# A change to a kernel

A Trainium2 kernel in raw Bass. Each change is traced through the code before it is run; then its result is given, and at the end why.

## The inputs

From the reference program:

~~~python
kernel_name = 'mk_flamingo_gated_d2_seqx_r4_b24d50'
~~~

The reference program's inputs, by name, type and shape:

~~~text
x: float32 [8, 112, 1024]
ctx_4096: float32 [8, 375, 1024]
g_xattn: float32 [2]
g_ffn: float32 [2]
L0_xattn_Wq: float32 [1024, 4096]
L0_xattn_Wk: float32 [1024, 1024]
L0_xattn_Wv: float32 [1024, 1024]
L0_xattn_Wo: float32 [4096, 1024]
L0_xattn_q_norm_w: float32 [128]
L0_xattn_k_norm_w: float32 [128]
L0_ffn_weight: float32 [1024, 1024]
L1_xattn_Wq: float32 [1536, 1024]
L1_xattn_Wk: float32 [384, 1024]
L1_xattn_Wv: float32 [384, 1024]
L1_xattn_Wo: float32 [1024, 1536]
L1_ffn_A: float32 [8, 16, 1024]
L1_ffn_B: float32 [8, 1024, 16]
L1_ffn_Wr: float32 [8, 1024]
L1_ffn_br: float32 [8]
~~~

## The kernel

This version passes the check below. Parts that the changes do not touch are left out, as marked.

~~~python
from collections import namedtuple
from contextlib import ExitStack
import math
import numpy as np
import concourse.bass as bass
from concourse import mybir
F32 = mybir.dt.float32
F32R = mybir.dt.float32r
ACT = mybir.ActivationFunctionType
ALU = mybir.AluOpType
AX = mybir.AxisListType
BATCH, QLEN, HID = 8, 112, 1024
CTX = 375
# ... lines 14 to 16 left out
P = 128
TT = TOKENS // P
KS = HID // P
CT = 3
CR = CTX // CT
# ... lines 22 to 24 left out
BANK = 512
# ... lines 26 to 35 left out
    for _ in program:
# ... lines 37 to 46 left out
def flamingo(nc, x, ctx4096, g_xattn, g_ffn, wq0, wk0, wv0, wo0, qw0, kw0, wffn0,
# ... lines 48 to 50 left out
    def sem(name):
        in_use.append(nc.alloc_semaphore(name=name))
# ... lines 53 to 61 left out
    def dram(name, shape, dt=F32):
        return nc.dram_tensor(name, shape, dt, kind="Internal").ap()
# ... lines 64 to 72 left out
    with stack:
        ident = sb(stack, "ident", [P, P])
# ... lines 75 to 80 left out
        def first_layer():
            D, CW = L0.d, L0.cw
            NX = (BATCH * CTX + P - 1) // P
            NT = NX + TT
            NP = (NT + 1) // 2
            NQ = L0.kvh
            NJ = 7
            HK = KS // 2
# ... lines 89 to 95 left out
            xin = at("p0_xin", [P, 2, HID], F32, X0 + 16384)
# ... lines 97 to 104 left out
            xf = [at("p0_xf0", [P, 2, KS, P], F32, R2 + 40960), at("p0_xf1", [P, 2, KS, P], F32, X0 + 16384)]
# ... lines 106 to 123 left out
            xb, tb = pb[5:7], pb[7]
            qy, qt = pb[5:7], [pb[7], pb[4]]
            c_loaded, c_made, gated = sem("c_loaded"), sem("c_made"), sem("gated")
            xin_loaded, xf_loaded, v_stored, q_stored = ([sem(f"p0_{n}{p}") for p in range(2)] for n in ("xl", "xfl", "vst", "qst"))
            raw_loaded, bg_loaded, bg_stored = ([sem(f"p0_{n}{r}") for r in range(4)] for n in ("rawl", "bgl", "bgs"))
            quad_loaded = [sem(f"p0_quad{r}") for r in range(4)]
            ws_loaded = [sem(f"p0_wsl{j}") for j in range(NJ)]
            bg_summed, padded, xt_stored, k_stored = sem("p0_bgsum"), sem("p0_pad"), sem("p0_xtst"), sem("p0_kst")
            w_sum_dve, w_sum_pool, w_hi, w_lo_dve, w_lo_pool = (sem(f"p0_{n}") for n in ("wsumd", "wsump", "whi", "wlod", "wlop"))
            x_turned, x_copied, x_summed, x_hi, x_lo, x_lo_pool = (sem(f"p0_{n}") for n in ("xturn", "xcopy", "xsum", "xhi", "xlo", "xlop"))
            y_done, c_set, c_add = (sem(f"p0_{n}") for n in ("ydone", "cset", "cadd"))
            squared, summed, rooted, inverted, normed = (sem(f"p0_{n}") for n in ("sq_s", "sum_s", "root_s", "inv_s", "norm_s"))
            k_turned, k_staged = sem("p0_kturn"), sem("p0_kstaged")
            l_stats, l_mv, l_sd, l_rstd, l_shift, l_done = (sem(f"p0_{n}") for n in ("lst", "lmv", "lsd", "lrstd", "lshift", "ldone"))
            xq_loaded = [sem(f"p0_xql{i}") for i in range(4)]
            xq_hi, xq_lo = sem("p0_xqhi"), sem("p0_xqlo")
            q_ready, q_normed, q_turned, q_staged = (sem(f"p0_{n}") for n in ("qready", "qnorm", "qturn", "qstaged"))
# ... lines 141 to 147 stand in the diff
            ALONE = {1: ((0, 0), (0, 1), ALU.add), 2: (0, 0), 3: (0, 0), 6: (0, 1)}
            W_SUM = {2: ((0, 0), (1, 1), ALU.add), 3: ((0, 1), (1, 1), ALU.subtract), 4: ((1, 0), (0, 0), ALU.subtract),
                     5: ((0, 0), (0, 1), ALU.add), 6: ((1, 0), (1, 1), ALU.add)}
            W_PLAIN = {0: (0, 0), 1: (1, 1)}
# ... lines 152 to 177 stand in the diff
                    for p in range(NP):
                        yield from pair(w, p)
            def pair(w, p):
                nw, np = (w, p + 1) if p + 1 < NP else (w + 1, 0)
                js = list(steps(p))
                slots = {j: [] for j in js}
                after = {j: js[min(m + 1, len(js) - 1)] for m, j in enumerate(js)}
                if nw < 2:
# ... lines 186 to 192 stand in the diff
                        slots[after[at_j]].append(("XL", nw, np, i))
# ... lines 194 to 200 stand in the diff
                            slots[j + 1].insert(0, ("M", p, c))
                        slots[6].append(("K", p, 1))
                        slots[6].append(("N", p, 0))
                    else:
                        slots[3].insert(0, ("N", p, 1))
# ... lines 206 to 241 stand in the diff
            assert all(y_at[e] == n for e, n in made.items())
            sum_at = {e[1:]: n for n, e in enumerate(e for e in order if e[0] == "XH" and summing(e[2], e[3]))}
            low_dve = {e[1:]: n for n, e in enumerate(e for e in order if e[0] == "XL" and e[3] not in (3, 4))}
            low_pool = {e[1:]: n for n, e in enumerate(e for e in order if e[0] == "XL" and e[3] in (3, 4))}
            turn_at = {e[1:]: n for n, e in enumerate(e for e in order if e[0] == "X")}
            norm_at = {e[1:]: n for n, e in enumerate(e for e in order if e[0] == "N")}
            key_at = {e[1:]: n for n, e in enumerate(e for e in order if e[0] == "K")}
            lat_at = {e[1]: n for n, e in enumerate(e for e in order if e[0] == "L")}
            set_by, add_by = {}, {}
            for e in order:
                if e[0] == "E":
                    w, p, j = e[1:]
# ... lines 254 to 263 stand in the diff
                if j in (3, 4):
                    eng.wait_ge(x_lo_pool, low_pool[w, p, j] + 1)
                else:
                    eng.wait_ge(x_lo, low_dve[w, p, j] + 1)
            def wait_pair(eng, w, p):
                for j in steps(p)[-1], 4 if late(p) else 3:
                    wait_x(eng, w, p, j)
            def sum_w(eng, signal, j):
                a, b, op = W_SUM[j]
                eng.wait_ge(quad_loaded[QUAD[a]], 16)
                eng.wait_ge(quad_loaded[QUAD[b]], 16)
                for k in range(HK):
                    eng.tensor_tensor(wr[j][:, 1, k, :], quads[QUAD[a]][:, k, :], quads[QUAD[b]][:, k, :], op).then_inc(signal, 1)
            def low_x(eng, signal, w, p, j):
                n = made[w, p, j]
                eng.wait_ge(x_hi, n + 1)
                if summing(p, j):
                    src = xr[:, n % 10, 1, :, :]
                else:
                    t, h = x_of(p, j)
                    src = xf[0 if w == 0 else p % 2][:, t, HK * h:HK * h + HK, :]
                eng.tensor_tensor(xs[:, n % 10, 1, :, :], src, f32(xs[:, n % 10, 0, :, :]), ALU.subtract).then_inc(signal, 1)
            def previous(w, p, back):
                p -= back
                return (w, p) if p >= 0 else (w - 1, p + NP) if w else None
# ... lines 289 to 295 stand in the diff
                eng.wait_ge(w_lo_pool, m * HK // 2)
            def wait_slab(eng, s):
                if s % 2:
                    eng.wait_ge(w_lo_pool, N_WK // 2 + s // 2 + 1)
                else:
                    eng.wait_ge(w_lo_dve, N_WK + N_WK // 2 + s // 2 + 1)
            def slab(s):
                return raw[:, s // 2 % 4, s % 2, :]
# ... lines 304 to 314 stand in the diff
                t = i - NX
                return kl_d[c * G:(c + 1) * G, :, t * P:(t + 1) * P].rearrange("g d s -> d g s")
            def v_target(i, c):
                cols = slice(c * CW, (c + 1) * CW)
                if i < NX:
                    return v_d[i * P:i * P + rows(i), cols]
                return vl_d[(i - NX) * P:(i - NX + 1) * P, cols]
            def v_stored_by(p):
                return 16 * sum(4 if late(m) else 2 for m in range(p % 2, p + 1, 2))
            class Room:
                @staticmethod
                def stored(sp):
                    sp.wait_ge(k_stored, 16 * N_KEY)
                    sp.wait_ge(v_stored[0], v_stored_by(NP - 2))
                    sp.wait_ge(v_stored[1], v_stored_by(NP - 1))
# ... lines 330 to 339 left out
                def room(pool):
                    pool.wait_ge(q_ready, 1)
                    pool.wait_ge(k_stored, 16 * N_KEY)
# ... lines 343 to 365 left out
            with nc.Block() as block:
                @block.sync
                def _(sp):
                    def load_x(i):
                        if i >= 2:
                            sp.wait_ge(x_turned, tiles_by(i - 2))
                        if i == NX - 1:
                            sp.wait_ge(padded, 2)
                        src = ctx_rows[i * P:i * P + rows(i), :] if i < NX else x_rows[(i - NX) * P:(i - NX + 1) * P, :]
                        sp.dma_start(xin[0:rows(i), i % 2, :], src).then_inc(xin_loaded[i % 2], 16)
                    def load_xf(p):
                        if p >= 2:
                            wait_pair(sp, 1, p - 2)
                        else:
                            wait_pair(sp, 0, NP - 1)
# ... lines 381 to 387 stand in the diff
                            for j in (0, 1):
# ... lines 389 to 393 left out
                    def load_sum(m):
                        j, k = B_SUMS[m]
                        if m < 4:
                            sp.wait_ge(w_lo_dve, N_WK)
                        else:
                            sp.wait_ge(bg_stored[m % 4], 16 * (m // 4))
                        for o, (h, c) in enumerate(W_SUM[j][0:2]):
                            sp.dma_start(raw[:, m % 4, o, :], wv0[h * BANK + k * P:h * BANK + (k + 1) * P, c * CW:(c + 1) * CW]).then_inc(bg_loaded[m % 4], 16)
                    def store_sum(m):
                        j, k = B_SUMS[m]
# ... lines 404 to 413 stand in the diff
                    sp.dma_start(kw[:], kw0.rearrange("(n a) -> n a", a=1)).then_inc(c_loaded, 16)
                    sp.dma_start(brb[:], br1.rearrange("(a n) -> a n", a=1).broadcast_to([P, 8])).then_inc(c_loaded, 16)
# ... lines 416 to 429 stand in the diff
                            sp.wait_ge(k_staged, key_at[p, c] + 1)
# ... lines 431 to 439 left out
                        elif e[0] == "E" and e[1] == 1 and e[3] >= 3:
# ... lines 441 to 445 left out
                        if e[0] == "E" and e[1:] == (0, 12, 6):
                            for r in range(4):
                                sp.wait_ge(bg_stored[r], 16 * (len(B_SUMS) // 4))
# ... lines 449 to 455 stand in the diff
                        if e[0] == "XH" and e[1] == 1 and e[3] == steps(e[2])[0]:
# ... lines 457 to 460 left out
                            elif p + 1 < NP:
                                load_xf(p + 1)
# ... lines 463 to 474 stand in the diff
                        q, t = n // TT, T_ORDER[n % TT]
# ... lines 476 to 492 left out
                    for i in range(3):
                        sp.dma_start(xc_raw[:, i, 1, :, :], xT_d[i]).then_inc(xc_loaded[i], 16)
                @block.gpsimd
                def _(pool):
                    pool.memset(ident[:], 0.0).then_inc(c_made, 1)
# ... lines 498 to 500 left out
                    pool.affine_select(out=ident[:], in_=ident[:], compare_op=ALU.not_equal, fill=1.0,
                                       base=0, pattern=[[-1, P]], channel_multiplier=1).then_inc(c_made, 1)
                    def cut(s):
                        w, k = slab_to(s)
# ... lines 505 to 511 stand in the diff
                        elif e[0] == "XH" and summing(*e[2:]):
# ... lines 513 to 515 left out
                            if w == 0:
                                pool.wait_ge(x_copied, max(turn_at[p, q] for q in range(4 if late(p) else 2)
                                                           if x_turn_tile(q, not late(p)) in (a, b)) + 1)
                            else:
                                pool.wait_ge(xf_loaded[p % 2], 16 * (p // 2) + 16)
                            if n >= 10:
                                pool.wait_ge(y_done, n - 9)
                            src = xf[0 if w == 0 else p % 2]
                            pool.tensor_tensor(xr[:, n % 10, 1, :, :], src[:, a[0], HK * a[1]:HK * a[1] + HK, :],
                                               src[:, b[0], HK * b[1]:HK * b[1] + HK, :], op).then_inc(x_summed, 1)
                        elif e[0] == "B":
                            m = e[1] - 2
# ... lines 528 to 531 left out
                        elif e[0] == "WV":
                            j, m = e[1], V_ORDER.index(e[1])
# ... lines 534 to 540 stand in the diff
                            pool.memset(xin[64:P, (NX - 1) % 2, :], 0.0).then_inc(padded, 1)
                            pool.wait_ge(padded, 2)
                        elif e[0] == "WQ" and e[1] % 2:
# ... lines 544 to 546 left out
                    finish(att.gpsimd(pool))
                @block.tensor
# ... lines 549 to 564 stand in the diff
                        wait_x(pe, w, p, j)
                        back = previous(w, p, 1)
                        alone = not late(p)
                        if back is not None:
# ... lines 569 to 574 left out
                            else:
                                last_j = ends[{5: 3, 6: 4}.get(j, j)]
                                src = (pw, pp, last_j) if (pw, pp, last_j) in add_by else (pw, pp, 3)
                                pe.wait_ge(c_add, add_by[src])
                        if not alone and j == 5:
                            pe.wait_ge(c_add, add_by[w, p, 3])
# ... lines 581 to 589 stand in the diff
                        last.then_inc(y_done, 1)
                    def turn_k(p, c):
# ... lines 592 to 596 left out
                        for g in range(G):
                            last = pe.transpose(tb[:, g * P:g * P + r], cb[0:r, p % 2, c, g * D:(g + 1) * D], ident[0:r, 0:r])
                        last.then_inc(k_turned, 1)
                    def q_product(n):
                        q, t = n // TT, T_ORDER[n % TT]
                        if q == 0:
                            pe.wait_ge(xq_lo, n + 1)
                        if n == 0:
                            pe.wait_ge(k_staged, N_KEY)
                            pe.wait_ge(c_add, N_ADD)
                            pe.wait_ge(x_copied, len(turn_at))
# ... lines 608 to 610 left out
                        for k in range(KS):
                            if n % TT == 0:
                                wait_slab(pe, q * KS + k)
                            last = product(pe, qy[n % 2][:], xq[:, t, 0, k, :], xq[:, t, 1, k, :],
                                           w[:, 0, k, :], w[:, 1, k, :], k == 0, k == KS - 1)
                        last.then_inc(q_ready, 1)
                    def turn_q(n):
# ... lines 618 to 620 left out
                        for g in range(G):
                            last = pe.transpose(qt[n % 2][:, g * P:(g + 1) * P], qn[:, n % 2, g * D:(g + 1) * D], ident[:])
                        last.then_inc(q_turned, 1)
# ... lines 624 to 643 left out
                def _(act):
                    def copy_x(p, q):
                        t, h = x_turn_tile(q, not late(p))
                        n = turn_at[p, q]
                        act.wait_ge(x_turned, n + 1)
                        if p:
                            wait_pair(act, 0, p - 1)
                            act.wait_ge(xt_stored, 16 * p)
                        act.activation(xf[0][:, t, HK * h:HK * h + HK, :], xb[n % 2][:].rearrange("p (m s) -> p m s", m=HK), ACT.Copy).then_inc(x_copied, 1)
                    def high_x(w, p, j):
                        n = made[w, p, j]
                        if n >= 10:
                            act.wait_ge(y_done, n - 9)
                        if summing(p, j):
                            act.wait_ge(x_summed, sum_at[w, p, j] + 1)
                            src = xr[:, n % 10, 1, :, :]
                        else:
                            t, h = x_of(p, j)
                            if w == 0:
                                act.wait_ge(x_copied, max(turn_at[p, q] for q in range(4 if late(p) else 2) if x_turn_tile(q, not late(p)) == (t, h)) + 1)
                            else:
                                act.wait_ge(xf_loaded[p % 2], 16 * (p // 2) + 16)
                            src = xf[0 if w == 0 else p % 2][:, t, HK * h:HK * h + HK, :]
                        act.activation(xs[:, n % 10, 0, :, :], src, ACT.Copy).then_inc(x_hi, 1)
                    def take(w, p, j):
                        if j >= 2:
                            return
                        act.wait_ge(y_done, y_at[w, p, j] + 1)
                        past = previous(w, p, 2)
                        for c, s in (((2, 1.0), (3, -1.0)) if j == 0 else ((1, 1.0), (0, -1.0))):
                            if past is not None:
                                pw, pp = past
                                if pw == 0:
                                    if (pp, c) in key_at:
                                        act.wait_ge(k_turned, key_at[pp, c] + 1)
                                else:
                                    act.wait_ge(v_stored[pp % 2], v_stored_by(pp))
                            elif w == 0 and p == 1:
# ... lines 682 to 689 stand in the diff
                        r = rows(quarter(c, p)[0])
                        act.wait_ge(c_add, add_by[0, p, {1: 3, 2: 4, 3: 5, 0: 6}[c]])
# ... lines 692 to 699 left out
                    def put_k(p, c):
                        r, n = rows(quarter(c, p)[0]), key_at[p, c]
                        act.wait_ge(k_turned, n + 1)
# ... lines 703 to 717 left out
                    def cut_w(s):
                        w, k = slab_to(s)
                        act.wait_ge(raw_loaded[s // 2 % 4], 16 * (s // 8) + 16)
                        if k == 0:
                            q = s // KS
                            if q == 0:
                                act.wait_ge(y_done, y_at[1, NP - 1, 1] + 1)
                            elif q == 1:
                                act.wait_ge(y_done, N_Y)
                            else:
                                act.wait_ge(q_ready, TT * (q - 1))
                        act.activation(w[:, 0, k, :], slab(s), ACT.Copy).then_inc(w_hi, 1)
# ... lines 730 to 740 left out
                    def put_q(n):
                        p = n % 2
                        act.wait_ge(q_turned, n + 1)
# ... lines 744 to 750 stand in the diff
                            copy_x(*e[1:])
                        elif e[0] == "XH":
                            high_x(*e[1:])
                        elif e[0] == "WK":
# ... lines 755 to 769 stand in the diff
                            act.wait_ge(c_loaded, 80)
# ... lines 771 to 773 left out
                        elif e[0] == "E":
# ... lines 775 to 777 left out
                        elif e[0] == "M":
                            root(*e[1:])
                        elif e[0] == "K":
# ... lines 781 to 806 left out
                def _(dve):
                    def take(w, p, j):
                        if not adds(p, j):
                            return
                        dve.wait_ge(y_done, y_at[w, p, j] + 1)
# ... lines 812 to 817 left out
                    def total(p, c):
# ... lines 819 to 823 left out
                        dve.tensor_reduce(inv[0:r, n % 4, :], sq[0:r, :].rearrange("p (g d) -> p g d", g=G), AX.X, ALU.add).then_inc(summed, 1)
# ... lines 825 to 832 left out
                    def layer_norm(t):
# ... lines 834 to 837 left out
                        dve.wait_ge(xin_loaded[i % 2], 16 * (i // 2) + 16)
                        for h in range(2):
                            dve.bn_stats(stats[:, p, h, :], xin[:, i % 2, h * BANK:(h + 1) * BANK]).then_inc(l_stats, 1)
# ... lines 841 to 850 left out
                    def cut_w(s):
                        w, k = slab_to(s)
                        dve.wait_ge(w_hi, 2 * N_WK + s + 1)
                        dve.tensor_tensor(w[:, 1, k, :], slab(s), f32(w[:, 0, k, :]), ALU.subtract).then_inc(w_lo_dve, 1)
# ... lines 855 to 858 left out
                    def norm_q(n):
# ... lines 860 to 863 left out
                        dve.tensor_reduce(q_inv[:, p, :], q_sq[:].rearrange("p (g d) -> p g d", g=G), AX.X, ALU.add).then_inc(summed, 1)
# ... lines 865 to 871 left out
                                          q_inv[:, p, :].unsqueeze(2).broadcast_to([P, G, D]), ALU.mult).then_inc(q_normed, 1)
# ... lines 873 to 883 stand in the diff
                            j, m = e[1], V_ORDER.index(e[1])
                            for k in range(0, HK, 2):
                                dve.wait_ge(w_hi, N_WK + HK * m + k + 1)
                                dve.tensor_tensor(ws[j][:, 1, k, :], raw_of(j, k), f32(ws[j][:, 0, k, :]), ALU.subtract).then_inc(w_lo_dve, 1)
                        elif e == ("K", 0, 1):
                            dve.wait_ge(c_loaded, 80)
                            dve.tensor_scalar(qw[:], qw[:], L0.scale, None, ALU.mult).then_inc(gated, 1)
                        elif e[0] == "E":
# ... lines 892 to 894 left out
                        elif e[0] == "M":
# ... lines 896 to 918 left out
        def attend(n, L, wo, x_sb, place, banks, ready, source=None, tail_count=4):
            D, U, NB = L.d, L.units, BATCH
# ... lines 921 to 924 left out
            NG = L.kvh
            NK = G * D // P
            NS = 2 * NK
            PIECES = 2 * TT
            RAW = 2
# ... lines 930 to 965 left out
            w_hi = [place(f"whi{i}", [P, NK, BANK], F32R) for i in range(3)]
# ... lines 967 to 980 left out
            qk_loaded, v_loaded, r_loaded, r_stored = ([sem(f"{tag}_{w}{p}") for p in range(2)] for w in ("qkl", "vl", "rl", "rst"))
            raw_loaded = [sem(f"{tag}_rawl{r}") for r in range(RAW)]
            q_hi, k_hi, q_cut, k_cut, v_hi, v_cut = (sem(f"{tag}_{w}") for w in ("qhi", "khi", "qcut", "kcut", "vhi", "vcut"))
# ... lines 984 to 1101 left out
            def tensor(pe):
# ... lines 1103 to 1111 left out
                def turn(u, x):
# ... lines 1113 to 1117 left out
                    for h in range(G):
                        last = pe.transpose(tb[x % 2][0:r, h * QLEN:(h + 1) * QLEN], pr[:, p, h, x * CR:x * CR + r], ident[0:QLEN, 0:QLEN])
# ... lines 1120 to 1134 left out
                def project_piece(q, bank):
# ... lines 1136 to 1139 left out
                    for k in range(NK):
                        last = product(pe, bank[:], oh[g % 2][:, k, t * P:(t + 1) * P], ol[g % 2][:, k, t * P:(t + 1) * P],
# ... lines 1142 to 1158 left out
                def turn_slab(u):
                    if flip and u % NB in SLAB_AT:
# ... lines 1161 to 1167 left out
                        for m in range(G):
                            last = pe.transpose(y[:, m * P:(m + 1) * P], raw[:, w % RAW, m * P:(m + 1) * P], ident[:])
# ... lines 1170 to 1203 left out
                first = PIECES * (NG - 1)
# ... lines 1205 to 1280 left out
            def vector(dve):
# ... lines 1282 to 1360 left out
                first = PIECES * (NG - 1)
# ... lines 1362 to 1366 left out
        def second_layer():
            L, D, CW = L1, L1.d, L1.cw
            NX = (BATCH * CTX + P - 1) // P
# ... lines 1370 to 1403 left out
            NW = EX + ER
# ... lines 1405 to 1425 left out
            w_turned, w_hi, w_lo = (sem(f"mid_{n}") for n in ("wturn", "whi", "wlo"))
# ... lines 1427 to 1537 left out
            order = list(events())
# ... lines 1539 to 1577 left out
            NG = NF + 3
# ... lines 1579 to 1583 left out
            xb, ub, db = at_banks[3:5], at_banks[5:7], at_banks[1:3]
# ... lines 1585 to 1600 left out
            with nc.Block() as block:
                @block.sync
                def _(sp):
# ... lines 1604 to 1659 left out
                def _(pool):
# ... lines 1661 to 1667 left out
                def _(pe):
                    def turn_w(s):
# ... lines 1670 to 1674 left out
                        for m in range(FS):
                            last = pe.transpose(tb[s % 2][:, m * P:(m + 1) * P], w1_raw[:, c, m, k * P:(k + 1) * P], ident[:])
                        last.then_inc(w_turned, 1)
                    def keys(i):
# ... lines 1679 to 1682 left out
                        for k in range(KS):
                            if i == 0:
                                pe.wait_ge(w_lo, k + 1)
                            last = product(pe, kb[0:r, 0:CW], xc[:, p, 0, k, 0:r], xc[:, p, 1, k, 0:r],
                                           w1[:, 0, 0, k, :], w1[:, 0, 1, k, :], k == 0, k == KS - 1)
                        last.then_inc(k_done, 1)
                    def values(i):
# ... lines 1690 to 1695 left out
                        for k in range(KS):
                            if i == 0:
                                pe.wait_ge(w_lo, KS + k + 1)
                            last = product(pe, vb[0:r, 0:CW], x_hi[:, k, 0:r], x_lo[:, k, 0:r],
                                           w1[:, 1, 0, k, :], w1[:, 1, 1, k, :], k == 0, k == KS - 1)
                        last.then_inc(v_done, 1)
                    def turn_keys(i):
# ... lines 1703 to 1706 left out
                        for m in range(G):
                            last = pe.transpose(bb[0:D, m * P:m * P + r], yn[0:r, i % 2, m * D:(m + 1) * D], ident[0:r, 0:r])
                        last.then_inc(b_done, 1)
                    def turn_x(n):
# ... lines 1711 to 1714 left out
                        for q in range(2):
                            if n:
                                pe.wait_ge(t_lo, 2 * n - 1 + q)
                            for m in range(G):
                                k = G * q + m
                                last = pe.transpose(tb[q][:, m * P:(m + 1) * P], xn[:, n % 2, k * P:(k + 1) * P], ident[:])
                            last.then_inc(t_done, 1)
                    def forward(t, h):
# ... lines 1723 to 1729 left out
                        for k in range(KS):
                            last = product(pe, fb[h][:], xt[:, t % 2, 0, k, :], xt[:, t % 2, 1, k, :],
                                           wf_hi[:, k, cols], wf_lo[:, k, cols], k == 0, k == KS - 1)
                        last.then_inc(f_done, 1)
                    def turn_q(f):
                        pe.wait_ge(q_loaded[f % 2], 16 * (f // 2) + (16 * EX if f == NG - 1 else 16))
                        for q in range(2):
# ... lines 1737 to 1741 left out
                            for m in range(G):
                                k = G * q + m
                                last = pe.transpose(tb[q][:, m * P:m * P + r], rows_q[0:r, f % 2, k * P:(k + 1) * P], ident[0:r, 0:r])
                            last.then_inc(q_turned, 1)
                    def columns(f, g):
# ... lines 1747 to 1759 left out
                        for k in range(KS):
                            last = product(pe, ob[n % 4][:, 0:width(g)].rearrange("p (t n) -> p t n", n=P), s_hi[:, k, :], s_lo[:, k, :],
# ... lines 1762 to 1784 left out
                    for e in tail():
# ... lines 1786 to 1789 left out
                        elif e[0] == "T":
                            pe.wait_ge(n_done, t + 1)
                            for q in range(2):
                                if t:
                                    pe.wait_ge(x_lo, 2 * t - 1 + q)
                                for m in range(G):
                                    k = G * q + m
                                    last = pe.transpose(xb[q][:, m * P:(m + 1) * P], ln_x[:, p, k * P:(k + 1) * P], ident[:])
# ... lines 1798 to 2080 left out
        xT_d = dram("xT0_d", ((BATCH * CTX + P - 1) // P + TT, P, KS, P))
# ... lines 2082 to 2091 left out
def kernel(**inputs):
# ... lines 2093 to 2098 left out
    for name in _INS:
        a = _np.ascontiguousarray(inputs[name])
        arrays[f"in_{name}_dram"] = a
        args.append(nc.dram_tensor(f"in_{name}_dram", a.shape, _mybir.dt.from_np(a.dtype), kind="ExternalInput").ap())
    args.append(nc.dram_tensor("out_0_dram", (BATCH, QLEN, HID), _mybir.dt.float32, kind="ExternalOutput").ap())
# ... lines 2104 to 2106 left out
~~~

## The check

Each version is built for the chip and then run in the instruction-level simulator with its race detector on. The run must end, and the outputs must be finite and agree with the reference within bounds. A version can fail by a data race, a semaphore race, a deadlock, NaN or inf, wrong values, a read of memory that it has not written, or a refusal by the build. The simulator fills memory that was never written with NaN and refuses most reads of bytes that still belong to an earlier tile.

## Change 1, to the kernel above

~~~diff
--- before.py
+++ after.py
@@ -141,7 +141,13 @@
             def rows(i):
                 return BATCH * CTX - (NX - 1) * P if i == NX - 1 else P
             def steps(p):
-                return range(NJ) if 2 * p + 1 < NT else (1, 2, 3, 6)
+                return range(NJ) if p else (1, 2, 3, 6)
+            def first(p):
+                return 2 * p - 1 if p else 0
+            def tile_of(p, t):
+                return first(p) + t
+            def pair_of(i):
+                return (i + 1) // 2
             X_SUM = {0: ((1, 0), (1, 1), ALU.add), 1: ((0, 0), (0, 1), ALU.add), 2: ((0, 0), (1, 1), ALU.add),
                      5: ((1, 0), (0, 0), ALU.subtract), 6: ((0, 1), (1, 1), ALU.subtract)}
             X_PLAIN = {3: (0, 0), 4: (1, 1)}
@@ -152,26 +158,27 @@
             QUAD = {(0, 0): 0, (1, 1): 1, (0, 1): 2, (1, 0): 3}
             ADDS = {2: (0, 3), 3: (1, 3), 4: (2, 0), 5: (3,), 6: (0,)}
             def x_of(p, j):
-                if 2 * p + 1 < NT:
+                if p:
                     return X_SUM.get(j) or X_PLAIN[j]
                 return ALONE[j]
             def summing(p, j):
                 return len(x_of(p, j)) == 3
             def adds(p, j):
-                return [c for c in ADDS.get(j, ()) if 2 * p + 1 < NT or c < 2]
+                return [c for c in ADDS.get(j, ()) if p or c < 2]
             def sets(p, j):
                 return [c for c, s in ((2, 1.0), (3, -1.0))] if j == 0 else [1, 0]
             def late(p):
-                return 2 * p + 1 < NT
+                return p > 0
             def events():
-                for j in range(NJ):
-                    if 2 <= j + 1 < NJ:
-                        yield ("WS", j + 1)
+                yield ("X", 0, 0)
+                yield ("X", 0, 1)
+                for m in range(4):
+                    j = W_ORDER[m]
+                    yield ("WS", W_ORDER[m + 1])
+                    if m == 3:
+                        yield ("WS", W_ORDER[5])
                     for k in range(HK):
                         yield ("WK", j, k)
-                    if j == 0:
-                        for q in range(4):
-                            yield ("X", 0, q)
                     yield ("XH", 0, 0, j)
                     yield ("XL", 0, 0, j)
                 for w in range(2):
@@ -186,7 +193,9 @@
                     for m, i in enumerate(steps(np)):
                         at_j = (0, 1, 2, 3, 4, 5, 6)[m]
                         if len(js) < NJ:
-                            at_j = js[min(m // 2, 3)]
+                            at_j = js[(m + 1) // 2]
+                        elif np == 0:
+                            at_j = (3, 4, 5, 6)[m]
                         elif w == 0 and nw == 0:
                             at_j = (1, 2, 3, 3, 4, 4, 5)[m] + (2 * np >= NX)
                         slots[at_j].append(("XH", nw, np, i))
@@ -194,7 +203,7 @@
                 if w == 0:
                     if nw == 0:
                         for q in range(4 if late(np) else 2):
-                            slots[q // 2 + (2 * np >= NX)].insert(q % 2, ("X", np, q))
+                            slots[js[q // 2 + (2 * np >= NX)]].insert(q % 2, ("X", np, q))
                     if late(p):
                         for j, c in ((3, 1), (4, 2), (5, 3)):
                             slots[j].insert(0, ("N", p, c))
@@ -206,36 +215,41 @@
                         slots[6].insert(0, ("M", p, 1))
                         slots[6].append(("N", p, 0))
                     if p:
-                        slots[js[0]] = [("M", p - 1, 0), ("K", p - 1, 2)] + slots[js[0]]
-                        slots[js[1]] = [("K", p - 1, 3)] + slots[js[1]]
-                        slots[js[2]] = [("K", p - 1, 0)] + slots[js[2]]
+                        slots[0] = [("M", p - 1, 0)] + ([("K", p - 1, 2)] if late(p - 1) else []) + slots[0]
+                        slots[1] = ([("K", p - 1, 3)] if late(p - 1) else []) + slots[1]
+                        slots[2] = [("K", p - 1, 0)] + slots[2]
+                    else:
+                        for m, j in enumerate((0, 4, 5)):
+                            slots[js[m]] = [("WK", j, k) for k in range(HK)] + slots[js[m]]
+                        slots[2] = [("WS", W_ORDER[6])] + slots[2]
                     if late(p):
-                        for j, i in ((4, 2 * p + 5), (5, 2 * p + 4)):
+                        for j, i in ((4, 2 * p + 4), (5, 2 * p + 3)):
                             if NX <= i < NT:
                                 slots[j].append(("L", i - NX))
                                 slots[j + 1].append(("LA", i - NX))
                         if 1 <= p <= 11:
                             slots[2].append(("B", 2 * (p - 1)))
                             slots[4].append(("B", 2 * (p - 1) + 1))
-                    if p == NP - 2:
-                        for j in (0, 4, 5):
-                            slots[j].append(("WV", j))
                     if p == NP - 1:
-                        for j in js:
-                            slots[j].append(("WV", j))
-                        slots[6].append(("M", p, 0))
-                        slots[6].append(("K", p, 1))
-                        slots[6].append(("K", p, 0))
+                        for m, j in enumerate(V_ORDER[:5]):
+                            slots[m + 2].append(("WV", j))
                 else:
-                    if p == NP - 2:
-                        slots[4] += [("XQ", 4), ("XQ", 5)]
+                    if p == 0:
+                        slots[1] = [("WV", V_ORDER[5])] + [("M", NP - 1, 0), ("K", NP - 1, 2)] + slots[1]
+                        slots[2] = [("WV", V_ORDER[6])] + [("K", NP - 1, 3)] + slots[2]
+                        slots[3] = [("K", NP - 1, 0)] + slots[3]
                     if p == NP - 1:
-                        slots[1] += [("WQ", k) for k in range(4)]
-                        slots[2] += [("WQ", k) for k in range(4, KS)] + [("XQ", 0)]
+                        slots[2] += [("WQ", k) for k in range(4)]
+                        slots[3] += [("WQ", k) for k in range(4, KS)]
+                        for t in range(3):
+                            slots[4 + t].append(("XQ", t))
                 for j in js:
                     yield ("Y", w, p, j)
                     yield ("E", w, p, j)
                     yield from slots[j]
+            W_ORDER = (1, 2, 3, 6, 0, 4, 5)
+            W_DVE, W_POOL = (2, 5), (3, 6, 4)
+            V_ORDER = (1, 2, 3, 0, 4, 6, 5)
             order = list(events())
             y_at = {e[1:]: n for n, e in enumerate(e for e in order if e[0] == "Y")}
             made = {e[1:]: n for n, e in enumerate(e for e in order if e[0] == "XH")}
@@ -254,10 +268,11 @@
                     set_by[w, p, j] = max(set_by.values(), default=0) + (2 if j < 2 else 0)
                     add_by[w, p, j] = max(add_by.values(), default=0) + len(adds(p, j))
             N_Y, N_SET, N_ADD, N_KEY = len(y_at), max(set_by.values()), max(add_by.values()), len(key_at)
-            V_ORDER = [e[1] for e in order if e[0] == "WV"]
+            assert [e[1] for e in order if e[0] == "WK"] == [j for j in W_ORDER for _ in range(HK)]
+            assert [e[1] for e in order if e[0] == "WV"] == list(V_ORDER)
             N_WK = NJ * HK
             B_SUMS = [(j, k) for j in sorted(W_SUM) for k in range(HK)]
-            T_ORDER = (4, 5, 0, 1, 2, 3, 6)
+            T_ORDER = range(TT)
             def raw_of(j, k):
                 return raw[:, 2 * j + k // 2, k % 2, :] if j < 2 else wr[j][:, 1, k, :]
             def wait_x(eng, w, p, j):
@@ -289,7 +304,7 @@
             def x_turn_tile(q, alone):
                 return (0, q) if alone else ((1, 0), (1, 1), (0, 0), (0, 1))[q]
             def tiles_by(i):
-                return turn_at[i // 2, 1 if i % 2 or i == NT - 1 else 3] + 1
+                return turn_at[pair_of(i), 3 if i % 2 else 1] + 1
             def wait_slab_v(eng, j):
                 m = V_ORDER.index(j) + 1
                 eng.wait_ge(w_lo_dve, N_WK + m * HK // 2)
@@ -304,11 +319,11 @@
             def slab_to(s):
                 return wb[0 if s // KS % 2 == 0 else 3], s % KS
             def xq_group(t):
-                return {4: 0, 5: 0, 0: 1, 1: 1, 2: 2, 3: 2, 6: 3}[t]
+                return t // 2
             def q_stored_by(p, n):
                 return sum(1 for m in range(n) if m % 2 == p)
             def quarter(c, p):
-                return 2 * p + c // 2, c % 2
+                return tile_of(p, c // 2), c % 2
             def k_target(i, c):
                 if i < NX:
                     return kT_d[c * CW:(c + 1) * CW, i * P:i * P + rows(i)].rearrange("(g d) s -> d g s", g=G)
@@ -381,7 +396,7 @@
                             sp.wait_ge(x_turned, len(turn_at))
                             sp.wait_ge(xt_stored, 16 * NP)
                         n = 2 if late(p) else 1
-                        sp.dma_start(xf[p % 2][:, 0:n, :, :], xT_d[2 * p:2 * p + n].rearrange("t p k n -> p t k n")).then_inc(xf_loaded[p % 2], 16)
+                        sp.dma_start(xf[p % 2][:, 0:n, :, :], xT_d[first(p):first(p) + n].rearrange("t p k n -> p t k n")).then_inc(xf_loaded[p % 2], 16)
                     def load_w(m):
                         c, r = m // 4, 2 * (m % 4)
                         if m < 4:
@@ -404,10 +419,10 @@
                         sp.wait_ge(bg_summed, m + 1)
                         sp.dma_start(wsum_d[j, k], raw[:, m % 4, 0, :]).then_inc(bg_stored[m % 4], 16)
                     def load_xq(n):
-                        for t in ((4, 5), (0, 1), (2, 3), (6,))[n]:
+                        for t in ((0, 1), (2, 3), (4, 5), (6,))[n]:
                             sp.dma_start(xq_raw[:, t, 1, :, :], xT_d[NX + t]).then_inc(xq_loaded[n], 16)
+                    load_x(0)
                     load_x(1)
-                    load_x(0)
                     sp.dma_start(gates[:, 0:2], g_xattn.rearrange("(a n) -> a n", a=1).broadcast_to([P, 2])).then_inc(c_loaded, 16)
                     sp.dma_start(gates[:, 2:4], g_ffn.rearrange("(a n) -> a n", a=1).broadcast_to([P, 2])).then_inc(c_loaded, 16)
                     sp.dma_start(qw[:], qw0.rearrange("(n a) -> n a", a=1)).then_inc(c_loaded, 16)
@@ -416,14 +431,14 @@
                     for e in order:
                         if e[0] == "X":
                             p, q = e[1:]
-                            if q == 1 and late(p) and 2 * p + 3 < NT:
-                                load_x(2 * p + 3)
-                            elif q == 3 and 2 * p + 2 < NT:
+                            if q == 1 and 2 * p + 2 < NT:
                                 load_x(2 * p + 2)
+                            elif q == 3 and 2 * p + 1 < NT:
+                                load_x(2 * p + 1)
                             if q == (3 if late(p) else 1):
                                 n = 2 if late(p) else 1
                                 sp.wait_ge(x_copied, turn_at[p, q] + 1)
-                                sp.dma_start(xT_d[2 * p:2 * p + n].rearrange("t p k n -> p t k n"), xf[0][:, 0:n, :, :]).then_inc(xt_stored, 16)
+                                sp.dma_start(xT_d[first(p):first(p) + n].rearrange("t p k n -> p t k n"), xf[0][:, 0:n, :, :]).then_inc(xt_stored, 16)
                         elif e[0] == "K":
                             p, c = e[1:]
                             i, h = quarter(c, p)
@@ -449,7 +464,7 @@
                             for j in (0, 1):
                                 h, c = W_PLAIN[j]
                                 sp.dma_start(raw[:, 2 * j:2 * j + 2].rearrange("p a b n -> p (a b) n"), block_of(wv0, h, c)).then_inc(ws_loaded[j], 16)
-                        if e[0] == "E" and e[1] == 0 and ((e[2] == NP - 2 and e[3] in (4, 5)) or (e[2] == NP - 1 and e[3] in (2, 3, 6))):
+                        if e[0] == "E" and e[1:3] == (0, NP - 1) and e[3] >= 2:
                             w, p, j = e[1:]
                             sp.wait_ge(y_done, y_at[w, p, j] + 1)
                             sp.dma_start(wr[j][:, 1, :, :], wsum_d[j].rearrange("k p n -> p k n")).then_inc(ws_loaded[j], 16)
@@ -463,12 +478,9 @@
                         if e[0] == "E" and e[1:] == (1, 1, 6):
                             for m in range(4):
                                 load_w(m)
-                        if e[0] == "E" and e[1:] == (1, NP - 2, 4):
-                            sp.wait_ge(y_done, y_at[1, NP - 2, 4] + 1)
-                            load_xq(0)
-                        if e[0] == "E" and e[1] == 1 and e[2] == NP - 1 and e[3] in (2, 3):
+                        if e[0] == "E" and e[1:3] == (1, NP - 1) and e[3] in (2, 3, 4):
                             sp.wait_ge(y_done, y_at[e[1:]] + 1)
-                            load_xq(e[3] - 1)
+                            load_xq(e[3] - 2)
                     sp.wait_ge(v_stored[0], v_stored_by(NP - 2))
                     load_xq(3)
                     def store_q(n):
@@ -505,7 +517,7 @@
                         pool.wait_ge(w_hi, 2 * N_WK + s + 1)
                         pool.tensor_tensor(w[:, 1, k, :], slab(s), f32(w[:, 0, k, :]), ALU.subtract).then_inc(w_lo_pool, 1)
                     for e in order:
-                        if e[0] == "WS" and e[1] in (2, 4, 6):
+                        if e[0] == "WS" and e[1] in W_POOL:
                             sum_w(pool, w_sum_pool, e[1])
                         elif e[0] == "XL" and e[3] in (3, 4):
                             low_x(pool, x_lo_pool, *e[1:])
@@ -534,7 +546,7 @@
                             for k in range(1, HK, 2):
                                 pool.wait_ge(w_hi, N_WK + HK * m + k + 1)
                                 pool.tensor_tensor(ws[j][:, 1, k, :], raw_of(j, k), f32(ws[j][:, 0, k, :]), ALU.subtract).then_inc(w_lo_pool, 1)
-                        elif e == ("X", NX // 2 - 2, 1):
+                        elif e == ("X", pair_of(NX - 3), 3):
                             pool.wait_ge(x_turned, tiles_by(NX - 3))
                             pool.memset(xin[32:64, (NX - 1) % 2, :], 0.0).then_inc(padded, 1)
                             pool.wait_ge(padded, 1)
@@ -549,16 +561,16 @@
                 def _(pe):
                     def turn_x(p, q):
                         t, h = x_turn_tile(q, not late(p))
-                        i, n = 2 * p + t, turn_at[p, q]
+                        i, n = tile_of(p, t), turn_at[p, q]
                         if i < NX:
-                            pe.wait_ge(xin_loaded[t], 16 * p + 16)
+                            pe.wait_ge(xin_loaded[i % 2], 16 * (i // 2) + 16)
                         else:
                             pe.wait_ge(l_done, lat_at[i - NX] + 1)
                         if n >= 2:
                             pe.wait_ge(x_copied, n - 1)
                         for m in range(HK):
                             k = HK * h + m
-                            last = pe.transpose(xb[n % 2][:, m * P:(m + 1) * P], xin[:, t, k * P:(k + 1) * P], ident[:])
+                            last = pe.transpose(xb[n % 2][:, m * P:(m + 1) * P], xin[:, i % 2, k * P:(k + 1) * P], ident[:])
                         last.then_inc(x_turned, 1)
                     def multiply(w, p, j):
                         n = y_at[w, p, j]
@@ -581,9 +593,10 @@
                         if not alone and j == 6:
                             pe.wait_ge(c_add, add_by[w, p, 4])
                         for k in range(HK):
-                            if w == 0 and p == 0:
-                                pe.wait_ge(w_lo_dve, HK * j + k + 1)
-                            elif w == 1 and p == 0 and k == 0:
+                            fresh = p == 0 or (p == 1 and j in (0, 4, 5))
+                            if w == 0 and fresh:
+                                pe.wait_ge(w_lo_dve, HK * W_ORDER.index(j) + k + 1)
+                            elif w == 1 and fresh and k == 0:
                                 wait_slab_v(pe, j)
                             last = product(pe, yb[j][:], xs[:, n % 10, 0, k, :], xs[:, n % 10, 1, k, :],
                                            ws[j][:, 0, k, :], ws[j][:, 1, k, :], k == 0, k == HK - 1)
@@ -682,8 +695,6 @@
                                 act.wait_ge(w_sum_pool, 3 * HK)
                                 act.wait_ge(w_sum_dve, 2 * HK)
                                 act.wait_ge(w_lo_dve, N_WK)
-                            if w == 1 and p < 2:
-                                act.wait_ge(k_turned, N_KEY)
                             act.activation(cb[:, p % 2, c, :], yb[j][:], ACT.Copy, scale=s).then_inc(c_set, 1)
                     def square(p, c):
                         n = norm_at[p, c]
@@ -744,7 +755,7 @@
                         if n >= 2:
                             act.wait_ge(q_stored[p], 16 * (n // 2))
                         act.activation(q_stage[:, p, :, :], qt[p][:].rearrange("p (g s) -> p g s", g=G), ACT.Copy, scale=qw[:]).then_inc(q_staged, 1)
-                    for r, (h, c) in enumerate(((0, 0), (1, 1), (0, 1), (1, 0))):
+                    for r, (h, c) in ((1, (1, 1)), (0, (0, 0)), (2, (0, 1)), (3, (1, 0))):
                         act.dma_start(quads[r], block_of(wk0, h, c)).then_inc(quad_loaded[r], 16)
                     for e in order:
                         if e[0] == "X":
@@ -755,15 +766,15 @@
                             j, k = e[1:]
                             if j < 2:
                                 act.wait_ge(quad_loaded[j], 16)
-                            elif j in (2, 4, 6):
-                                act.wait_ge(w_sum_pool, HK * ((2, 4, 6).index(j)) + k + 1)
+                            elif j in W_POOL:
+                                act.wait_ge(w_sum_pool, HK * W_POOL.index(j) + k + 1)
                             else:
-                                act.wait_ge(w_sum_dve, HK * ((3, 5).index(j)) + k + 1)
+                                act.wait_ge(w_sum_dve, HK * W_DVE.index(j) + k + 1)
                             act.activation(ws[j][:, 0, k, :], quads[j][:, k, :] if j < 2 else wr[j][:, 1, k, :], ACT.Copy).then_inc(w_hi, 1)
                         elif e[0] == "WV":
                             j = e[1]
                             act.wait_ge(ws_loaded[j], 16)
-                            act.wait_ge(y_done, y_at[0, NP - 2 if j in (0, 4, 5) else NP - 1, j] + 1)
+                            act.wait_ge(y_done, y_at[0, NP - 1, j] + 1)
                             for k in range(HK):
                                 act.activation(ws[j][:, 0, k, :], raw_of(j, k), ACT.Copy).then_inc(w_hi, 1)
                         elif e == ("K", 0, 1):
@@ -873,11 +884,11 @@
                     for e in order:
                         if e[0] == "XL" and e[3] not in (3, 4):
                             low_x(dve, x_lo, *e[1:])
-                        elif e[0] == "WS" and e[1] in (3, 5):
+                        elif e[0] == "WS" and e[1] in W_DVE:
                             sum_w(dve, w_sum_dve, e[1])
                         elif e[0] == "WK":
                             j, k = e[1:]
-                            dve.wait_ge(w_hi, HK * j + k + 1)
+                            dve.wait_ge(w_hi, HK * W_ORDER.index(j) + k + 1)
                             dve.tensor_tensor(ws[j][:, 1, k, :], quads[j][:, k, :] if j < 2 else wr[j][:, 1, k, :],
                                               f32(ws[j][:, 0, k, :]), ALU.subtract).then_inc(w_lo_dve, 1)
                         elif e[0] == "WV":
~~~

### Trace

1. The hunks in order.
- `steps`, `x_of`, `adds`, `late`: the lone pair moves from p = 15 to p = 0. `first`, `tile_of` and `pair_of` give the tile numbers.
- `events()`: new opening in `W_ORDER`, new slots for XH, X, M/K, WK/WS, L/LA, WV, WQ and XQ.
- `V_ORDER`, `T_ORDER`, `tiles_by`, `xq_group` and `quarter` are re-indexed.
- SP: `load_x` order, `xT_d` slices, the `wr` reload at pair 15, and `load_xq`.
- Pool: the `W_POOL` test and the pad event.
- PE: `turn_x` slot and wait, and `fresh` waits on `w_lo_dve`.
- ACT: one `k_turned` wait removed, quad DMA order, `w_sum_*` indices, and the WV wait.
- DVE: `W_DVE` and the `w_hi` index.

2. Sizes. NX = ceil(3000/128) = 24, TT = 7, NT = 31, NP = 16. Pair 0 holds tile 0, pair 1 holds tiles 1 and 2, and pair 15 holds tiles 29 and 30. Every tile is covered once.

3. Do the `xin` loads line up? `load_x(0)` fills slot 0 and `load_x(1)` fills slot 1. X(0,1) issues `load_x(2)`, which waits for `tiles_by(0)` = turn_at[0,1]+1. X(1,1) issues tile 4 after even tile 2 is turned, since q = 0,1 is t = 1. X(1,3) issues tile 3 after tile 1. At p = 14 the loads are 30 and 29. PE waits `16 * (i // 2) + 16` on `xin_loaded[i % 2]`, and each parity loads in ascending order. This closes.

4. Is the pad for tile 23 ordered? `pair_of(21)` = 11, so Pool acts at X(11,3) and waits for `tiles_by(21)` = turn_at[11,3]+1. SP calls `load_x(23)` at the same event behind `padded` = 2. The slot is 1 in both places, so it closes.

5. Weight cutting. WK order is 1,2,3,6 in the opening. Pair 0 then puts 0, 4 and 5 into slots js[0], js[1], js[2] = 1, 2, 3. WS order is 2,3,6,0,4, then 5 at the front of slot 2. Pool sums 3,6,4, matching `W_POOL` indices 0,1,2; DVE sums 2,5, matching `W_DVE`. PE for j = 6 waits HK*3+k+1, and for j = 5 in pair 1 waits HK*6+k+1 = 25..28, both reached. WS(0) matches no engine, which is harmless because j = 0 reads `quads`.

6. X buffers. XH numbers 0..3 come in the opening; pair 0 then adds 4, then 5 and 6, then 7 and 8, then 9 and 10. Number 10 waits for `y_done` ≥ 1, which Y0 gives. XH(0,1,0) sits in slot 1 after X(1,0) and X(1,1); XH(0,1,1) sits in slot 2 after X(1,2) and X(1,3). No cycle appears here.

7. Value weights. WV goes 1,2,3,0,4 in slots 2..6 of (0,15), then 6 and 5 in slots 1 and 2 of (1,0). Each waits for `y_at[0,15,j]+1`, which is already in order. Y(1,0,6) follows WV 6, and Y(1,1,5) follows WV 5. This closes.

8. Removed `k_turned` wait. For (1,0) `previous(...,2)` is (0,14), and for (1,1) it is (0,15). Those are the last users of each `cb` parity, and their K events come earlier in `order`. The remaining `key_at` wait covers them.

9. Is every key quarter still produced? The late branch has `slots[6].append(("K", p, 1))`. The other branch holds only `slots[3].insert(0, ("N", p, 1))`, `slots[6].insert(0, ("M", p, 1))` and `slots[6].append(("N", p, 0))`. The lone pair used to get its K(p,1) from the `p == NP - 1` block, which the change deletes. Pair 1 now adds M(0,0) and K(0,0); K(0,2) and K(0,3) are rightly skipped by `late(p - 1)`. No line yields ("K", 0, 1). `key_at` has 15*4 + 1 = 61 entries where 62 quarters exist.

10. What hangs on that event? Three things.
- Keys of tile 0, c = 1 never reach `kT_d`; since N_KEY is counted from the list, no wait notices.
- DVE runs `dve.wait_ge(c_loaded, 80)` and the `qw` scaling with `.then_inc(gated, 1)` only under `e == ("K", 0, 1)`. `gated` loses that increment, and `qw` stays unscaled.
- ACT runs `act.wait_ge(c_loaded, 80)` only under the same test among the printed lines.

11. What is met first? The first key event is now K(0,0) in slot 2 of pair 1. ACT takes the ordinary `put_k` path. Its body is left out, but `kw` is the key weight, as `put_q` uses `scale=qw[:]` for queries. SP writes `kw` by DMA, counted on `c_loaded`. The printed waits ahead of that point on ACT are `x_turned`, `xt_stored`, `y_done`, `k_turned` and their kind; none is on `c_loaded`. The Trainium skill's DMA page says the ordering a kernel author has is the completion semaphore, and that completion is not FIFO per issuing engine. The read of `kw` is unordered with its DMA write unless a left-out line waits or the count of a later SP DMA covers it.

12. Later effects. A wait on `gated` in the left-out lines (one would be natural before `put_q`) would never be met, which would be a hang. If none stops the run, attention reads unwritten `kT_d`, which holds NaN.

13. Latent statistics. L order becomes 24, 26, 25, 28, 27, 30, 29. `layer_norm`'s choice of `p` is left out, so nothing is claimed.

14. Weighing. The missing ("K", 0, 1) is certain on every schedule. By position, the first consequence is the `kw` read in pair 1 with its `c_loaded` wait gone. The hang on `gated` and the unwritten keys come later, after all products. The forecast is a data race, with a hang as the nearest rival because the deciding waits are left out.

Verdict before the run: it fails with a data race (chance of passing: 3 in 100).

### Result

The version produced NaN or inf.

~~~text
NonfiniteError: kT0_d has 16384 nan elements, 34.13333333333333%
~~~

## Trying a fix

Step 9 found it: no line yields ("K", 0, 1). The 16384 NaNs fit that missing quarter, 128 rows by tile 0's 128 columns; 34.133% makes the read 48000 elements, 128 by CR * CT = 375. The lone-pair branch can append the event before N(p, 0), as the late branch does.

~~~diff
--- before.py
+++ after.py
@@ -214,4 +214,5 @@
                         slots[3].insert(0, ("N", p, 1))
                         slots[6].insert(0, ("M", p, 1))
+                        slots[6].append(("K", p, 1))
                         slots[6].append(("N", p, 0))
                     if p:
~~~

With K(0, 1) in slot 6 of pair 0, after M(0, 1), `key_at` counts 62 quarters, tile 0's second half is stored, and the `c_loaded` waits and the `qw` scaling return ahead of K(0, 0). It uses only earlier events, so no cycle appears. The risk is a second fault behind the NaN stop, likely in the query loads or value weights, whose left-out lines cannot be followed; a pass is the more probable outcome. Chance of passing: 84 in 100.

The patched version passed the check.

The run confirms that the added event removes the unwritten keys and that no second fault stops the check; the patched version was not run on a chip. The patch cures the fault and gives up nothing of the change. In the text of the try, "fit that missing quarter, 128 rows" needs care: a quarter in `k_target` covers `CW` rows, so 128 rows are likely one head's share. The forecast's risk in left-out lines was a guess.

## Why change 1 failed

The deciding rule comes from the code: a count taken from the event list cannot notice an event that the list lacks. `N_KEY = len(key_at)` shrank with the list, so `k_stored` still reached `16 * N_KEY` and released the reader. Before the change the `p == NP - 1` block appended `("K", p, 1)` for the lone pair. The NaN fill comes from the stated check. A chip would be harmed too: those DRAM bytes would hold whatever was there before.

The trace in hindsight. Step 9 reached the cause, and step 12 foresaw NaN in `kT_d`. Step 14 ranked the consequences wrongly. Step 11 says "The read of `kw` is unordered with its DMA write" only with a proviso, and step 14 drops the proviso, puts that read first and forecasts a race. It rests on the unprinted body of `put_k`, so a possible race was placed above the unwritten store, which is certain from printed lines. Step 12's hang likewise needed an unprinted wait on `gated`.

The printed `Room.stored` waits only for `16 * N_KEY` and the `v_stored` counts. Neither includes the missing quarter, so neither holds the reader back for it. The message names neither a race nor a hang.

The patched version yields `("K", 0, 1)` in slot 6 of pair 0, so it has neither the lost `gated` increment nor the skipped `c_loaded` wait, and that wait precedes `("K", 0, 0)`.

To carry over. When a special-case iteration moves in a generated event list, check that every event its old block added, and that is still needed, is still yielded, because totals and waits derived from the list shrink with it. Rank an unwritten store proved by printed lines above a race that needs an unprinted read.
